# A change to a kernel

A Trainium2 kernel in raw Bass. Each change is traced through the code before it is run; then its result is given, and at the end why.

## The inputs

From the reference program:

~~~python
kernel_name = 'mk_recurrent_d2_jaxref_r8_bb9a08'
~~~

The reference program's inputs, by name, type and shape:

~~~text
L0_attn_x: float32 [2, 1024, 512]
L0_attn_w_gate: float32 [1376, 512]
L0_attn_w_up: float32 [1376, 512]
L0_attn_w_down: float32 [512, 1376]
L0_ffn_weight: float32 [512, 512]
L0_ffn_bias: float32 [512]
L1_attn_Win: float32 [64, 512]
L1_attn_bin: float32 [64]
L1_attn_ln1_w: float32 [4, 64]
L1_attn_ln1_b: float32 [4, 64]
L1_attn_phz_re: float32 [4, 64]
L1_attn_phz_im: float32 [4, 64]
L1_attn_lc_re: float32 [4, 64]
L1_attn_lc_im: float32 [4, 64]
L1_attn_sc_lin: float32 [4, 64]
L1_attn_ln2_w: float32 [4, 64]
L1_attn_ln2_b: float32 [4, 64]
L1_attn_W1: float32 [4, 256, 64]
L1_attn_b1: float32 [4, 256]
L1_attn_W2: float32 [4, 64, 256]
L1_attn_b2: float32 [4, 64]
L1_attn_lnl_w: float32 [64]
L1_attn_lnl_b: float32 [64]
L1_attn_Wout: float32 [512, 64]
L1_attn_bout: float32 [512]
L1_ffn_W: float32 [512, 512]
L1_ffn_bias: float32 [512]
L1_ffn_A: float32 [16, 16, 512]
L1_ffn_Bf: float32 [16, 512, 16]
L1_ffn_coeffs: float32 [16]
L1_ffn_scales: float32 [16]
~~~

## The kernel

This version passes the check below. Parts that the changes do not touch are left out, as marked.

~~~python
from contextlib import ExitStack
import concourse.bass as bass
from concourse import mybir
F32 = mybir.dt.float32
F32R = mybir.dt.float32r
I32 = mybir.dt.int32
I8 = mybir.dt.int8
ALU = mybir.AluOpType
ACT = mybir.ActivationFunctionType
AX_X = mybir.AxisListType.X
P = 128
EPS = 1e-5
TOKENS, HID, INNER = 2048, 512, 1376
KH = HID // P
TILES = TOKENS // P
PAIRS = TILES // 2
# ... lines 17 to 19 left out
LOADED = 2 * (PAIRS - 2)
# ... lines 21 to 31 left out
A_STEPS = 2 + 2 + 3 * (STEPS - 1) + 1
PICKS = 11
WARM = 18
N_CONST = 5 + 2 * (STEPS + 1) + 8
BATCH, SEQ, DIM, DFF, DEPTH, VOCAB = 2, 1024, 64, 256, 4, 512
NB = 512
HALVES = SEQ // NB
PER_HALF = TILES // HALVES
FINE_BITS, COARSE_BITS = 5, 4
FINE, COARSE = 2 ** FINE_BITS, 2 ** COARSE_BITS
# ... lines 42 to 47 left out
N_START = N_RAD + 10
N_DOUBLING = 15
N_POWERS = 2 + FINE_BITS * N_DOUBLING
N_SMALL = N_START + N_POWERS + 2 + COARSE_BITS * N_DOUBLING
PHASES = 2 * DEPTH + 2
SPLIT = 4
PRODUCTS = 3 * KH
GATES = (2, 7, 5, 8, 2, 2)
def settled(engine, passed):
    engine.sem_inc(passed, 1)
def mixture_kernel(nc, x, wg_t, wu_t, wd_t, tern_w, ffn_bias, win_t, cols, last_cols, b1_cols,
# ... lines 59 to 64 left out
    with ExitStack() as ctx:
# ... lines 66 to 69 left out
        pool_passed, act_passed, dve_passed = sem("pool_passed"), sem("act_passed"), sem("dve_passed")
        ps_a = psum("ps_a", [P, 3, NB])
        ps_b = psum("ps_b", [P, 3, NB])
        ps_t = psum("ps_t", [P, 2, NB])
# ... lines 74 to 102 left out
        small = over_weights(4, DEPTH * FINE).rearrange("p j (l n) -> p j l n", n=FINE)
# ... lines 104 to 128 left out
        x1_ready = sem("x1_ready")
# ... lines 130 to 145 left out
        tb = sem("tb")
# ... lines 147 to 154 left out
        def norm2_eps(dve, t0, t1):
# ... lines 156 to 161 left out
            dve.tensor_scalar(v, v, EPS, None, ALU.add).then_inc(eps2, 1)
# ... lines 163 to 176 left out
        def tables_start(pool):
# ... lines 178 to 183 left out
            def run(*instructions):
                n[0] += len(instructions)
                for ins in instructions:
                    ins.then_inc(tb, 1)
                pool.wait_ge(tb, n[0])
# ... lines 189 to 204 left out
        def tables_powers(pool, half, first, last):
            n = [N_START + half * N_POWERS + (2 + N_DOUBLING * first if first else 0)]
            def run(*instructions):
                n[0] += len(instructions)
                for ins in instructions:
                    ins.then_inc(tb, 1)
                pool.wait_ge(tb, n[0])
            def tt(o, a, b, op):
                return pool.tensor_tensor(o, a, b, op)
            z = small[:, 2 * half:2 * half + 2, :, :]
            t0, t1, t2, t3 = (e_t[:, j, :] for j in range(4))
            e_re, e_im = e_c[:, 0, :], e_c[:, 1, :]
            if first == 0:
                run(pool.memset(z[:, 0, :, 0:1], 1.0), pool.memset(z[:, 1, :, 0:1], 0.0))
            for w in (2 ** j for j in range(first, last)):
                br, bi = (e.rearrange("p (l o) -> p l o", o=1).to_broadcast([P, DEPTH, w]) for e in (e_re, e_im))
                q = [tmp[:, j, :, 0:w] for j in range(4)]
                zr, zi = z[:, 0, :, 0:w], z[:, 1, :, 0:w]
                run(tt(q[0], zr, br, ALU.mult), tt(q[1], zi, bi, ALU.mult),
                    tt(q[2], zr, bi, ALU.mult), tt(q[3], zi, br, ALU.mult),
                    tt(t0, e_re, e_re, ALU.mult), tt(t1, e_im, e_im, ALU.mult), tt(t2, e_re, e_im, ALU.mult))
                run(tt(z[:, 0, :, w:2 * w], q[0], q[1], ALU.subtract),
                    tt(z[:, 1, :, w:2 * w], q[2], q[3], ALU.add),
                    tt(e_re, t0, t1, ALU.subtract), tt(e_im, t2, t2, ALU.add), tt(t3, t0, t1, ALU.add))
                run(pool.tensor_scalar(t3, t3, -1.0, 2.0, ALU.mult, ALU.add))
                run(tt(e_re, e_re, t3, ALU.mult), tt(e_im, e_im, t3, ALU.mult))
            assert n[0] == N_START + half * N_POWERS + 2 + N_DOUBLING * last
        with ExitStack() as actx:
# ... lines 233 to 250 left out
            gate2 = sb("gate2", [P, 2, HID])
# ... lines 252 to 269 left out
            pick = sb("pick", [P, 2, 8])
# ... lines 271 to 283 left out
            one = sb("one", [P, 1])
        with ExitStack() as bctx:
# ... lines 286 to 291 left out
            row_f = sb("row_f", [P, 2, HID])
            rot = sb("rot", [P, DEPTH, 2, NB])
            tbig = sb("tbig", [P, NB])
            w2 = sb("w2", [P, DEPTH * 2, DIM])
# ... lines 296 to 299 left out
            row_r = sb("row_r", [P, 2, HID], F32R)
# ... lines 301 to 311 left out
        wd_l = sem("wd_l")
# ... lines 313 to 339 left out
        candlow_ready = sem("candlow_ready")
# ... lines 341 to 349 left out
        mask_ready = sem("mask_ready")
# ... lines 351 to 354 left out
        down_out = sem("down_out")
# ... lines 356 to 360 left out
        units = []
# ... lines 362 to 364 left out
        N_GU = len(units)
# ... lines 366 to 371 left out
        def flag_sums(t):
            return ps_t[:, 0, t:t + 1]
        def flags(t):
            return ps_t[0:1, 0, t:t + 1]
        def slot_of(u):
            return (0, 1, 2, 3, 4, 6, 0, 1, 5, 4, 0, 1, 5, 0)[u]
        def slot_ap(u):
            _, rows, hi, _, parts = units[u]
            buf = (m_buf[:, 0, :], m_buf[:, 1, :], k_buf[:, 0, :], k_buf[:, 1, :], s_buf[:, 1, :],
                   xres[:].rearrange("p t h -> p (t h)"), wide[:])[slot_of(u)]
# ... lines 382 to 387 stand in the diff
            return [sem(f"{name}{c}") for c in range(HALVES)]
        last_in = sem("last_in")
        rows_in = sem("rows_in")
        rows_zero = sem("rows_zero")
        rows_hi = sem("rows_hi")
        rows_lo = sem("rows_lo")
# ... lines 394 to 406 left out
        w2_s = sem("w2_s")
        w2_in = sem("w2_in")
        bc_ps = sem("bc_ps")
        bc_s = sem("bc_s")
# ... lines 411 to 456 left out
        def feeding(phase):
            return (phase - 1) // 2, (phase - 1) % 2
# ... lines 459 to 463 left out
            return bankg[m % 2] if m < 4 else (bankx + bankg)[m % 4]
        TOKEN_BANK = (0, 1, 2, 3, 4, 5, 0, 1, 4, 5, 0, 6, 4, 5, 0, 6)
# ... lines 466 to 472 stand in the diff
        def taken(i):
# ... lines 474 to 479 stand in the diff
            def load_x(dst, done, p):
                sp.dma_start(dst[:, :, 0:HID].rearrange("q (n t) h -> q n t h", n=1),
                             x_pairs[:, bass.ds(p, 1), :, :]).then_inc(done, 16)
            sp.dma_start(xin[:, 0, :], x[0:P, :]).then_inc(x_first, 16)
            sp.dma_start(slot_ap(0), units[0][0]).then_inc(w_in[slot_of(0)], 16)
            sp.dma_start(xin[:, 1, :], x[P:2 * P, :]).then_inc(x_in, 16)
            for u in range(1, len(units)):
                prev = [v for v in range(u) if slot_of(v) == slot_of(u)]
                if prev:
# ... lines 489 to 495 stand in the diff
                    for t in range(2):
                        sp.dma_start(stage[:, 2 * t:2 * t + 2, :],
                                     tern_w[2 * P * t:2 * P * (t + 1), :].rearrange("(k p) n -> p k n", p=P)
                                     ).then_inc(tern_in, 16)
                if u == N_GU:
# ... lines 501 to 504 left out
            def second_layer():
                sp.wait_ge(gate_done, TILES)
# ... lines 507 to 513 left out
                sp.wait_ge(up_done, TILES)
                for i in range(3):
                    load_x1_group(sp, ORDER[i])
                sp.dma_start(win, win_t.rearrange("(k p) d -> p k d", p=P)).then_inc(win_in, 16)
            def pair(p, first=False):
# ... lines 519 to 525 stand in the diff
                sp.wait_ge(x1_mv, 2 * p)
                sp.dma_start(x1_pairs[:, bass.ds(p - 1, 1), :, :],
                             xres[:].rearrange("q (n t) h -> q n t h", n=1)).then_inc(x1_out, 16)
            pair(1, first=True)
            with sp.Fori(2, PAIRS - 1) as p:
                pair(p)
            sp.wait_ge(x1_out, 16 * STORED)
            load_x(xres, x_res, PAIRS - 2)
            second_layer()
            sp.wait_ge(x1_ready, 2 * (PAIRS - 1))
            load_x(xres, x_res, PAIRS - 1)
            sp.wait_ge(rows_zero, 1)
            for n, src in enumerate((f1_bias, bout)):
                for r in range(0, P if n else DIM, 32):
                    sp.dma_start(row_f[r:r + 1, n, :], src.rearrange("(o n) -> o n", o=1)).then_inc(rows_in, 16)
            sp.wait_ge(mask_ready, TILES)
            sp.dma_start(w2[:], w2_t.rearrange("l (m p) d -> p (l m) d", p=P)).then_inc(w2_in, 16)
            sp.dma_start(b1_c[:], b1_cols).then_inc(last_in, 16)
            sp.wait_ge(zt_psum, 2 * NG * PAIRS)
# ... lines 545 to 549 left out
            for m, t in enumerate(ORDERED):
                done = o_pool if on_pool(m) else o_dve
                sp.wait_ge(done, m // 2 + 1)
                sp.dma_start(out[t * P:(t + 1) * P, :], x1_row(t)).then_inc(o_out, 16)
            sp.wait_ge(o_out, 16 * TILES)
        @block.gpsimd
        def _(pool):
# ... lines 557 to 574 left out
            def residual(p, t, resident=False):
                if t == 0:
                    pool.wait_ge(x_res, 16 * p)
# ... lines 578 to 596 stand in the diff
                    residual(p, t)
            made = [0]
# ... lines 599 to 602 left out
            pool.wait_ge(gate_done, TILES)
# ... lines 604 to 617 left out
            for k in range(ER // P):
                pool.tensor_scalar(f_b[:, k, :], f_b[:, k, :], f_w[:, 0, k:k + 1], 0.0,
                                   ALU.mult, ALU.add).then_inc(fold_b, 1)
            tables_powers(pool, 0, 0, 2)
            pool.wait_ge(up_done, TILES)
            residual(PAIRS - 1, 0, resident=True)
            tables_powers(pool, 0, 2, 4)
# ... lines 625 to 649 stand in the diff
            def turn_real(l, c):
                pool.wait_ge(cv_wi[c], l + 1)
                settled(pool, pool_passed)
                pool.tensor_tensor(w_re[:, cs(c)], y[:, cs(c)], rot[:, l, 0, :], ALU.mult).then_inc(cv_wr[c], 1)
            def back_imaginary(l, c):
                pool.wait_ge(cv_ui[c], l + 1)
                pool.tensor_tensor(w_im[:, cs(c)], u_im[:, cs(c)], rot[:, l, 1, :], ALU.mult).then_inc(cv_b[c], 1)
            def last_sum(m):
                if on_pool(m):
                    t = ORDERED[m]
                    pool.wait_ge(o_used, m + 1)
                    pool.tensor_tensor(x1_row(t), g2[:, slot(t), :], x1_row(t), ALU.add).then_inc(o_pool, 1)
# ... lines 662 to 672 stand in the diff
            back_imaginary(0, 0)
            pool.wait_ge(h_ready[0], 2)
            tables_some(6, 9)
            for phase in range(1, PHASES):
                l, c = mixing(phase)
                k, d = feeding(phase)
                feeds = phase < PHASES - 1
# ... lines 680 to 694 left out
        def _(act):
            def split_hi(u):
                act.wait_ge(w_in[slot_of(u)], 16 * loads_before(u))
                act.activation(units[u][2], slot_ap(u), ACT.Copy).then_inc(w_hi, 1)
            def xt_high(p, t):
# ... lines 700 to 702 left out
                act.activation(xt_hi[:, t, :], ps_t[:, t, :], ACT.Copy).then_inc(xt_h, 1)
            def tern_copy(k):
                act.wait_ge(t_tr, k + 1)
                act.activation(q_t[:, k, :], ps_t[:, k % 2, :], ACT.Copy).then_inc(t_cp, 1)
# ... lines 707 to 717 left out
            split_hi(1)
            split_hi(2)
            split_hi(3)
            xt_high(0, 1)
            for u in range(4, N_GU - 1):
                split_hi(u)
            def silu_keys(p, t, wait_free):
                act.wait_ge(gate_done, 2 * p + t + 1)
# ... lines 726 to 732 stand in the diff
                               ACT.Silu).then_inc(s_ready, 1)
                if not wait_free and t == 0:
                    split_hi(N_GU - 1)
# ... lines 736 to 738 left out
            def search_start(p):
                done = A_STEPS * p
# ... lines 741 to 744 left out
                act.wait_ge(act_step, done + 2)
            def search(p, n):
                done = A_STEPS * p + (2 if n == 0 else 4 + 3 * (n - 1))
# ... lines 748 to 750 left out
                act.wait_ge(act_step, done + 1)
                if n == 0:
                    act.activation(c, below[:, 1:2], ACT.Identity, bias=c,
                                   scale=width_a[:, 0:1]).then_inc(act_step, 1)
                    act.wait_ge(act_step, done + 2)
# ... lines 756 to 762 left out
                act.wait_ge(act_step, done + 2)
                act.activation(cand[:, 1:2], side[:], ACT.Identity, bias=c,
                               scale=width_a[:, n:n + 1]).then_inc(act_step, 1)
                act.wait_ge(act_step, done + 3)
# ... lines 767 to 782 left out
            def gate_silu(p):
                for t in range(2):
                    act.wait_ge(q_biased, 2 * p + t + 1)
                    act.activation(gate2[:, t, :], gate2[:, t, :], ACT.Silu).then_inc(g_ready, 1)
            def pair(p, back, ahead, first=False, begun=0):
                for t in range(2):
                    silu_keys(p, t, not first)
                    if t == 0:
                        for i in range(begun):
                            zt_high(p, i)
                    if first and t == 0:
# ... lines 794 to 801 stand in the diff
                    if first:
                        if n == 0:
                            for k in range(2, KH):
# ... lines 805 to 813 stand in the diff
                        zt_high(p, n)
                    if begun and n in (2, 3, 4):
# ... lines 816 to 837 left out
            def take_tile(i):
                act.wait_ge(down_done, covered_until(i))
                act.wait_ge(xt_ps, i + 1)
                act.activation(xt[:, i, :], token_bank(i), ACT.Copy).then_inc(xt_a, 1)
# ... lines 842 to 855 left out
            def gate_hi(k):
                t = ORDERED[k]
                i = slot(t)
                act.wait_ge(down_done, LAST_DOWN)
                act.wait_ge(xt_v if takes_on_vector(i) else xt_a, taken(i))
                act.activation(xs_hi[:, k % SPLIT, :, :], xt[:, i, :].rearrange("p (k n) -> p k n", k=KH),
                               ACT.Copy).then_inc(xs_h, 1)
# ... lines 863 to 879 left out
            zt_high(PAIRS, 5)
            take_tile(0)
            take_tile(2)
            for k in range(2, KH):
                weights_high(k)
            act.wait_ge(tb, N_RAD)
            act.activation(rho[:], rad, ACT.Tanh).then_inc(rho_s, 1)
            act.wait_ge(mk, N_MK)
# ... lines 888 to 907 stand in the diff
                k, d = feeding(phase)
                feeds = phase < PHASES - 1
                q, n = 2 * l, 2 * k + 1
                splits = l < DEPTH and 2 * phase + 2 < TILES
# ... lines 912 to 915 left out
                if phase < PHASES - 1:
# ... lines 917 to 932 left out
        def _(dve):
            def split_lo(u):
                dve.wait_ge(w_hi, u + 1)
                dve.tensor_tensor(units[u][3], slot_ap(u), units[u][2].bitcast(F32),
                                  ALU.subtract).then_inc(w_lo, 1)
            def xt_low(p, t):
                dve.wait_ge(xt_h, 2 * p + t + 1)
                dve.tensor_tensor(xt_lo[:, t, :], ps_t[:, t, :], xt_hi[:, t, :].bitcast(F32),
                                  ALU.subtract).then_inc(xt_l, 1)
            def norm_stats(p):
                dve.wait_ge(x_in, 16 * (p + 1))
                for t in range(2):
                    dve.bn_stats(stats[:, t, :], xin[:, t, :]).then_inc(ln_st, 1)
                for t in range(2):
                    dve.wait_ge(ln_st, 2 * p + t + 1)
                    settled(dve, dve_passed)
                    dve.bn_aggr(mv[:, t, :], stats[:, t, :]).then_inc(ln_mv, 1)
                dve.wait_ge(ln_mv, 2 * p + 2)
                dve.tensor_scalar(var_eps[:], mv[:, :, 1], EPS, None, ALU.add).then_inc(ln_ve, 1)
            def norm_apply(p):
                dve.wait_ge(ln_rs, p + 1)
                for t in range(2):
                    dve.tensor_scalar(xin[:, t, :], xin[:, t, :], mv[:, t, 0:1], rstd[:, t:t + 1],
                                      ALU.subtract, ALU.mult).then_inc(xn_ready, 1)
            for t, loaded, made in ((0, x_first, ve_first), (1, x_in, ln_ve)):
# ... lines 958 to 963 left out
                dve.tensor_scalar(var_eps[:, t:t + 1], mv[:, t, 1:2], EPS, None, ALU.add).then_inc(made, 1)
                if t == 0:
                    dve.wait_ge(rs_first, 1)
                    dve.tensor_scalar(xin[:, 0, :], xin[:, 0, :], mv[:, 0, 0:1], rstd[:, 0:1],
                                      ALU.subtract, ALU.mult).then_inc(xn_ready, 1)
# ... lines 969 to 972 left out
            dve.tensor_scalar(xin[:, 1, :], xin[:, 1, :], mv[:, 1, 0:1], rstd[:, 1:2],
                              ALU.subtract, ALU.mult).then_inc(xn_ready, 1)
# ... lines 975 to 977 left out
            for u in range(4, N_GU):
                split_lo(u)
            def ternary_thresholds():
                dve.wait_ge(t_mag, KH)
                dve.tensor_scalar(thr, mags, 1.0 / HID, TERNARY, ALU.mult, ALU.mult).then_inc(t_thr, 1)
                dve.wait_ge(t_thr, 1)
                dve.tensor_scalar(thr_neg, thr, -1.0, None, ALU.mult).then_inc(t_thr, 1)
# ... lines 985 to 991 stand in the diff
                dve.wait_ge(t_neg, k + 1)
                dve.scalar_tensor_tensor(out=w, in0=w, scalar=thr[:, k:k + 1], in1=neg,
                                         op0=ALU.is_gt, op1=ALU.subtract).then_inc(t_q, 1)
            def product(p, t):
                dve.wait_ge(up_done, 2 * p + t + 1)
                dve.wait_ge(k_ready, 2 * p + t + 1)
                dve.tensor_tensor(s_buf[:, t, :], s_buf[:, t, :],
                                  ps_b[:].rearrange("p a n -> p (a n)")[:, 0:INNER],
                                  ALU.mult).then_inc(z_ready, 1)
# ... lines 1001 to 1005 left out
            def halve(p, n):
# ... lines 1007 to 1010 left out
                if n == STEPS - 1:
                    dve.tensor_copy(cand_low[:], c).then_inc(candlow_ready, 1)
                elif n:
                    dve.tensor_tensor(cand_low[:], c, width_d[:, n + 1:n + 2],
                                      ALU.subtract).then_inc(candlow_ready, 1)
                dve.tensor_scalar(junk_d[:], k_buf[:, 0, :], c, -float(DROP),
                                  ALU.is_lt, ALU.add, accum_out=e).then_inc(cnt_dve, 1)
                dve.wait_ge(cnt_dve, STEPS * p + n + 1)
                if n == 0:
                    dve.wait_ge(wid_ready, p + 1)
                    dve.scalar_tensor_tensor(out=c, in0=e, scalar=width_d[:, 0:1], in1=c,
                                             op0=ALU.mult, op1=ALU.add).then_inc(cand_ready, 1)
# ... lines 1023 to 1026 left out
                dve.wait_ge(candlow_ready, (STEPS - 1) * p + n)
                dve.tensor_tensor(c, cand_low[:], rise[:], ALU.add).then_inc(cand_ready, 1)
# ... lines 1029 to 1045 left out
            def choose(p, t):
                done = [PICKS * (2 * p + t)]
                def step(ins):
                    done[0] = done[0] + 1
                    ins.then_inc(picked, 1)
                    dve.wait_ge(picked, done[0])
# ... lines 1052 to 1068 left out
            def mask(p, t):
# ... lines 1070 to 1077 left out
                dve.scalar_tensor_tensor(out=m_buf[:, t, 0:INNER], in0=k_buf[:, t, :],
                                         scalar=tau[:, t:t + 1], in1=s_buf[:, t, :],
                                         op0=ALU.is_gt, op1=ALU.mult).then_inc(mask_ready, 1)
# ... lines 1081 to 1116 left out
            def zt_low(p, i):
# ... lines 1118 to 1120 left out
                dve.tensor_tensor(zt_lo[:, c0 * P:c1 * P], ps_t[:, i % 2, 0:(c1 - c0) * P],
                                  zt_hi[:, c0 * P:c1 * P].bitcast(F32), ALU.subtract).then_inc(zt_l, 1)
            def down_gate(p, t):
                dve.wait_ge(down_done, 2 * NG * (p - 1) + NG * (t + 1))
                dve.wait_ge(g_ready, 2 * (p - 1) + t + 1)
                dve.tensor_tensor(gate2[:, t, :], ps_a[:, t, :], gate2[:, t, :],
                                  ALU.mult).then_inc(down_out, 1)
            def q_bias(p, t, back):
                dve.wait_ge(q_done, 2 * p + t + 1)
                if back:
                    dve.wait_ge(x1_ready, 2 * (p - 1) + t + 1)
                dve.tensor_tensor(gate2[:, t, :], ps_b[:, t, :], bias_b[:], ALU.add).then_inc(q_biased, 1)
# ... lines 1133 to 1147 stand in the diff
                halve(0, 5)
                xt_low(1, 1)
                halve(0, 6)
# ... lines 1151 to 1157 stand in the diff
                largest_under(0, 1, False)
                zt_low(1, 0)
                choose(0, 1)
                product(1, 0)
# ... lines 1162 to 1167 left out
            def add_weights(k):
                dve.wait_ge(full, k + 1)
                dve.tensor_tensor(f_wt[:, k, :], bankf[k % 2], f_wt[:, k, :], ALU.add).then_inc(free, 1)
            def weights_low(k):
                dve.wait_ge(weff_h, k + 1)
                dve.tensor_tensor(weff_lo[:, k, :], f_wt[:, k, :], weff_hi[:, k, :].bitcast(F32),
                                  ALU.subtract).then_inc(weff_l, 1)
            def sum_stats(p, resident=False):
                rows = [x1[:, 2 * (p - 1) + t, :] if resident else xres[:, t, :] for t in range(2)]
                for t in range(2):
                    dve.wait_ge(x1_ready, 2 * (p - 1) + t + 1)
# ... lines 1179 to 1237 left out
            def last_pair(p):
# ... lines 1239 to 1257 left out
                sum_stats(p, resident=True)
# ... lines 1259 to 1262 left out
            with dve.Fori(2, PAIRS - 1) as p:
                pair(p)
            last_pair(PAIRS - 1)
            def take_tile(i):
# ... lines 1267 to 1276 stand in the diff
            def variance(q, c):
                dve.wait_ge(ln_var[c], q + 1)
                dve.tensor_scalar(lnv[:, c, :], bank2[c][:, 0:8], EPS, None, ALU.add).then_inc(ln_v[c], 1)
            def widen(q, c):
                dve.wait_ge(ln_r[c], q + 1)
                dve.tensor_copy(sq[:, cs(c)].rearrange("p (t d) -> p t d", d=DIM),
                                lnr[:, c, :].rearrange("p (t o) -> p t o", o=1).to_broadcast([P, 8, DIM])
# ... lines 1284 to 1292 left out
            def turn_imaginary(l, c):
                dve.wait_ge(tb, N_SMALL + 6 * l + 6)
                dve.wait_ge(ln_o[c], 2 * l + 1)
                dve.tensor_tensor(w_im[:, cs(c)], y[:, cs(c)], rot[:, l, 1, :], ALU.mult).then_inc(cv_wi[c], 1)
            def scan(l, c, imaginary):
                w, u, ready, done = (w_im, u_im, cv_wi, cv_ui) if imaginary else (w_re, u_re, cv_wr, cv_ur)
# ... lines 1299 to 1301 left out
                if c == 0:
                    first = u0[:, j, l:l + 1]
                else:
                    dve.wait_ge(cy, 2 * l + 2)
                    first = carry[:, j:j + 1]
                dve.tensor_tensor_scan(u[:, cs(c)], decays(c).to_broadcast([P, NB]), w[:, cs(c)],
                                       first, ALU.mult, ALU.add).then_inc(done[c], 1)
            def turn_back(l, c):
                dve.wait_ge(cv_ur[c], l + 1)
                dve.scalar_tensor_tensor(out=w_re[:, cs(c)], in0=u_re[:, cs(c)], scalar=pcol(l, C_SCL),
                                         in1=rot[:, l, 0, :], op0=ALU.mult, op1=ALU.mult).then_inc(cv_a[c], 1)
            def add_real(l, c):
                dve.wait_ge(cv_a[c], l + 1)
                dve.tensor_tensor(h[:, cs(c)], h[:, cs(c)], w_re[:, cs(c)], ALU.add).then_inc(cv_ab[c], 1)
            def hand_over(l):
# ... lines 1317 to 1322 left out
                dve.scalar_tensor_tensor(out=carry[:, 0:1], in0=b, scalar=im, in1=part[:, 0:1],
                                         op0=ALU.mult, op1=ALU.add).then_inc(cy, 1)
                dve.scalar_tensor_tensor(out=carry[:, 1:2], in0=b, scalar=re, in1=part[:, 1:2],
                                         op0=ALU.mult, op1=ALU.subtract).then_inc(cy, 1)
            def into_h(l, c):
                dve.wait_ge(cv_ab[c], l + 1)
                dve.wait_ge(cv_b[c], l + 1)
                dve.scalar_tensor_tensor(out=h[:, cs(c)], in0=w_im[:, cs(c)], scalar=pcol(l, C_SCL),
                                         in1=h[:, cs(c)], op0=ALU.mult, op1=ALU.add).then_inc(h_ready[c], 1)
            def fed(l, c):
                dve.wait_ge(ff_2[c], l + 1)
                dve.scalar_tensor_tensor(out=h[:, cs(c)], in0=bank1[c], scalar=bias_c[:, l:l + 1],
                                         in1=h[:, cs(c)], op0=ALU.add, op1=ALU.add).then_inc(h_ready[c], 1)
            def residual(m):
                if not on_pool(m):
                    t = ORDERED[m]
                    dve.wait_ge(o_used, m + 1)
                    dve.tensor_tensor(x1_row(t), g2[:, slot(t), :], x1_row(t), ALU.add).then_inc(o_dve, 1)
# ... lines 1341 to 1344 left out
            def gate_lo(k):
                t = ORDERED[k]
                dve.wait_ge(xs_h, k + 1)
                dve.tensor_tensor(xs_lo[:, k % SPLIT, :, :], xt[:, slot(t), :].rearrange("p (k n) -> p k n", k=KH),
                                  xs_hi[:, k % SPLIT, :, :].bitcast(F32), ALU.subtract).then_inc(xs_l, 1)
            def weight_means(w, at, n, loaded, count, done):
                mean = off[:, at:at + n]
                dve.wait_ge(loaded, count)
                dve.tensor_reduce(mean, w, AX_X, ALU.add).then_inc(done, 1)
                dve.wait_ge(done, 1)
                dve.tensor_scalar(mean, mean, -1.0 / DIM, None, ALU.mult).then_inc(done, 1)
            def take_means(w, at, n, done):
                mean = off[:, at:at + n]
                dve.wait_ge(done, 2)
                dve.tensor_tensor(w, w, mean.rearrange("p (n o) -> p n o", o=1).to_broadcast([P, n, DIM]),
                                  ALU.add).then_inc(done, 1)
            def token_stats(j):
                t = TILES - 2 + j
                dve.wait_ge(x1_ready, t + 1)
                dve.bn_stats(stats2[:, j, :], x1_row(t)).then_inc(x1_bn, 1)
            def token_means():
                for j in range(2):
                    t = TILES - 2 + j
                    dve.wait_ge(x1_bn, t + 1)
                    dve.bn_aggr(x1[:, t, HID:ROW], stats2[:, j, :]).then_inc(x1_mv, 1)
            weight_means(win, 0, KH, win_in, 16, win_s)
            take_means(win, 0, KH, win_s)
            take_tile(1)
            zt_low(PAIRS, 5)
            for k in range(2):
                weights_low(k)
# ... lines 1376 to 1408 stand in the diff
                feeds = 0 < phase < PHASES - 1
                q, n = 2 * l, 2 * k + 1
                if phase == PHASES - 1:
                    output(4)
                    output(5)
                if phase:
                    variance(q, c)
                    if l < DEPTH:
# ... lines 1417 to 1421 left out
                    if phase == PHASES - 1:
                        residual(3)
# ... lines 1424 to 1427 left out
                    if l < DEPTH:
                        decay(l, c)
                    if feeds:
# ... lines 1431 to 1436 stand in the diff
                    scan(l, c, True)
                    scan(l, c, False)
# ... lines 1439 to 1452 left out
                else:
                    residual(5)
                    residual(7)
                    for m in range(PER_HALF, TILES):
                        output(m)
                        if m > PER_HALF:
                            residual(m - 1)
# ... lines 1460 to 1465 stand in the diff
                pe.wait_ge(xn_ready, 2 * p + t + 1)
                for k in range(KH):
                    last = pe.transpose(ps_t[:, t, k * P:(k + 1) * P], xin[:, t, k * P:(k + 1) * P], ident[:])
# ... lines 1469 to 1475 stand in the diff
                    for n, (xs, ws) in enumerate(((xh, hi), (xh, lo), (xl, hi))):
                        if first and n < 2:
                            pe.wait_ge(w_lo if n else w_hi, unit0 + k + 1)
                        elif first and k == 0:
# ... lines 1480 to 1483 left out
                last.then_inc(done, 1)
            def zt_transpose(p, i):
                n = 2 * NG * (p - 1) + i
                t, (c0, c1) = i // NG, GROUPS[i % NG]
                pe.wait_ge(mask_ready, 2 * (p - 1) + t + 1)
# ... lines 1489 to 1496 left out
                if not (isinstance(n, int) and n < 2):
                    pe.wait_ge(zt_l, n - 1)
                for c in range(c0, c1):
                    last = pe.transpose(ps_t[:, i % 2, (c - c0) * P:(c - c0 + 1) * P],
                                        m_buf[:, t, c * P:(c + 1) * P], ident[:])
                last.then_inc(zt_psum, 1)
            def down(p, i):
# ... lines 1504 to 1510 stand in the diff
                    zl = zt_lo[0:rows, c * P:(c + 1) * P]
                    for n, (zs, ws) in enumerate(((zh, wd_hi), (zh, wd_lo), (zl, wd_hi))):
# ... lines 1513 to 1548 left out
            def flag(p, t):
# ... lines 1550 to 1552 left out
                pe.matmul(flag_sums(t), one[:].to_broadcast([P, P]), bad[:, t:t + 1], start=True, stop=True).then_inc(bad_sum, 1)
# ... lines 1554 to 1563 left out
            def up_project(p, t, between=None, at=2):
                if t == 1:
                    pe.wait_ge(z_ready, 2 * p + 1)
                elif not (isinstance(p, int) and p == 0):
                    pe.wait_ge(q_biased, 2 * p)
                project(p, t, wu_hi, wu_lo, ps_b, up_done, KH, between, at)
            def tern_transpose(k):
                pe.wait_ge(t_q, KH)
                if k < 2:
                    pe.wait_ge(xt_l, k + 1)
                else:
                    pe.wait_ge(t_cp, k - 1)
                for o in range(KH):
                    last = pe.transpose(ps_t[:, k % 2, o * P:(o + 1) * P],
                                        stage[:, o, k * P:(k + 1) * P], ident[:])
                last.then_inc(t_tr, 1)
            def first_pair():
# ... lines 1581 to 1589 stand in the diff
                pe.wait_ge(z_ready, 2)
                for t in range(2):
                    ternary(0, t)
            def second_pair():
                gate_project(1, 0)
                up_project(1, 0, lambda: flag(0, 0))
# ... lines 1596 to 1650 left out
            def tokens(i):
                if i in (0, 1):
                    pe.wait_ge(q_biased, TILES)
                elif i in (2, 3):
                    pe.wait_ge(free, KH)
                elif i in (4, 5):
                    pe.wait_ge(zt_l, LAST_DOWN - 5 + i)
                elif i == PER_HALF + 3:
                    pe.wait_ge(down_out, TILES)
                held = [j for j in range(i) if TOKEN_BANK[j] == TOKEN_BANK[i]]
                if held:
                    pe.wait_ge(xt_v if takes_on_vector(held[-1]) else xt_a, taken(held[-1]))
                pe.wait_ge(xn_s, i + 1)
                for k in range(KH):
                    last = pe.transpose(token_bank(i)[:, k * P:(k + 1) * P], xn_tile(i)[:, k * P:(k + 1) * P],
                                        ident[:])
                last.then_inc(xt_ps, 1)
# ... lines 1668 to 1675 left out
            def project_in(c):
                pe.wait_ge(win_s, 3)
                last_take = (c + 1) * PER_HALF - 1
                pe.wait_ge(xt_a, sum(not takes_on_vector(i) for i in range(last_take + 1)))
                pe.wait_ge(xt_v, sum(takes_on_vector(i) for i in range(last_take + 1)))
                if c == 0:
                    pe.wait_ge(down_out, TILES - 1)
# ... lines 1683 to 1692 left out
            def variances(q, c):
                if q == 0 and c == 0:
                    pe.wait_ge(bc_s, 1)
# ... lines 1696 to 1701 left out
            def spread(q, c):
                pe.wait_ge(ln_w[c], q + 1)
                for j in range(4):
                    last = pe.transpose(bank2[c][:, j * P:(j + 1) * P],
                                        sq[:, c * NB + j * P:c * NB + (j + 1) * P], ident[:])
                last.then_inc(ln_bc[c], 1)
            def gate_step(i):
                k, n = i // (PRODUCTS + 1), i % (PRODUCTS + 1)
                if n == PRODUCTS:
                    pe.wait_ge(rows_lo, 3)
                    pe.matmul(bankg[k % 2], ones_r[:], row_r[:, 0, :], start=False, stop=True).then_inc(g_full, 1)
# ... lines 1713 to 1748 left out
            steps = iter(range(TILES * (PRODUCTS + 1)))
            def gates(n):
                for _ in range(n):
                    gate_step(next(steps))
# ... lines 1753 to 1759 left out
            for i in range(4, 6):
                tokens(i)
            center_biases()
            for i in range(6, PER_HALF):
                tokens(i)
            down(last, 5)
            project_in(0)
# ... lines 1767 to 1780 stand in the diff
                feeds = phase < PHASES - 1
                fill = GATES if l < DEPTH else (0,) * len(GATES)
                q, n = 2 * l, 2 * k + 1
                if feeds:
                    center_rows(n, d)
                    gates(fill[0])
# ... lines 1787 to 1794 left out
                    if phase == 1:
                        pe.wait_ge(last_in, 16 * N_LAST)
                        pe.wait_ge(w2_s, 3)
# ... lines 1798 to 1800 left out
                    if l == DEPTH:
                        pe.wait_ge(g_done, TILES)
# ... lines 1803 to 1811 left out
                else:
                    pe.wait_ge(f_free, FF * DEPTH)
# ... lines 1814 to 1832 left out
    data = {
        "x": a["L0_attn_x"].reshape(TOKENS, HID),
        "wg_t": t("L0_attn_w_gate"), "wu_t": t("L0_attn_w_up"), "wd_t": t("L0_attn_w_down"),
        "tern_w": a["L0_ffn_weight"], "ffn_bias": a["L0_ffn_bias"],
        "win_t": t("L1_attn_Win"),
        "cols": np.stack([l1(n) for n in per_layer], axis=1).transpose(2, 0, 1).reshape(DIM, DEPTH * NPAR),
# ... lines 1839 to 1862 left out
~~~

## The check

Each version is built for the chip and then run in the instruction-level simulator with its race detector on. The run must end, and the outputs must be finite and agree with the reference within bounds. A version can fail by a data race, a semaphore race, a deadlock, NaN or inf, wrong values, a read of memory that it has not written, or a refusal by the build. The simulator fills memory that was never written with NaN and refuses most reads of bytes that still belong to an earlier tile.

## Change 1, to the kernel above

~~~diff
--- before.py
+++ after.py
@@ -382,6 +382,9 @@
             n = HID * (parts or 1) if u >= N_GU else INNER
             ap = buf[0:rows, 0:n]
             return ap.rearrange("p (c n) -> p c n", c=parts) if parts else ap
+        def lows_through(u):
+            return sum(units[v][4] or 1 for v in range(N_GU, u + 1))
+        N_LOW = lows_through(len(units) - 1)
         def loads_before(u):
             return sum(slot_of(v) == slot_of(u) for v in range(u + 1))
         def by_half(name):
@@ -466,7 +469,7 @@
         def token_bank(i):
             return ([bank2[1]] + bankg + [bank2[0]] + bankx + [bank1[1]])[TOKEN_BANK[i]]
         def takes_on_vector(i):
-            return i % 2 == 1 if i < PER_HALF else i < PER_HALF + 4
+            return i in (1, 3) if i < PER_HALF else i < PER_HALF + 4
         LAST_DOWN = 2 * NG * PAIRS
         def covered_until(i):
             return LAST_DOWN - 2 if i < 4 else LAST_DOWN - 1 if i < 8 else LAST_DOWN
@@ -474,6 +477,22 @@
             return sum(takes_on_vector(j) == takes_on_vector(i) for j in range(i + 1))
         def sc(c, j):
             return slice(c * NB + j * P, c * NB + (j + 1) * P)
+        def tables(engine, passed, l, first, last):
+            done = [N_SMALL + 6 * l + first]
+            def pick(j, fine):
+                v = small[:, j, l, 0:FINE if fine else COARSE]
+                v = v.rearrange("p (o n) -> p o n" if fine else "p (n o) -> p n o", o=1)
+                return v.to_broadcast([P, COARSE, FINE])
+            fr, fi, cr, ci = pick(0, True), pick(1, True), pick(2, False), pick(3, False)
+            co, si, t = (v.rearrange("p (a b) -> p a b", b=FINE)
+                         for v in (rot[:, l, 0, :], rot[:, l, 1, :], tbig[:]))
+            steps = ((t, ci, fi, ALU.mult), (co, cr, fr, ALU.mult), (co, co, t, ALU.subtract),
+                     (t, ci, fr, ALU.mult), (si, cr, fi, ALU.mult), (si, si, t, ALU.add))
+            for o, a, b, op in steps[first:last]:
+                engine.wait_ge(tb, done[0])
+                settled(engine, passed)
+                engine.tensor_tensor(o, a, b, op).then_inc(tb, 1)
+                done[0] += 1
         block = ctx.enter_context(nc.Block())
         @block.sync
         def _(sp):
@@ -489,7 +508,7 @@
                     if prev[-1] < N_GU:
                         sp.wait_ge(w_lo, prev[-1] + 1)
                     else:
-                        sp.wait_ge(wd_l, prev[-1] - N_GU + 1)
+                        sp.wait_ge(wd_l, lows_through(prev[-1]))
                     sp.wait_ge(w_hi, prev[-1] + 1)
                 sp.dma_start(slot_ap(u), units[u][0]).then_inc(w_in[slot_of(u)], 16)
                 if u == N_GU - 1:
@@ -519,7 +538,7 @@
                 sp.wait_ge(xt_psum, 2 * p + 2)
                 load_x(xin, x_in, p + 1)
                 if first:
-                    sp.wait_ge(wd_l, len(units) - N_GU)
+                    sp.wait_ge(wd_l, N_LOW)
                 else:
                     sp.wait_ge(x1_out, 16 * (p - 1))
                 load_x(xres, x_res, p - 1)
@@ -578,19 +597,30 @@
                 pool.wait_ge(down_out, 2 * (p - 1) + t + 1)
                 row = x1_row(2 * (p - 1) + t) if resident else xres[:, t, 0:HID]
                 pool.tensor_tensor(row, xres[:, t, 0:HID], gate2[:, t, :], ALU.add).then_inc(x1_ready, 1)
-            def down_low(u):
+            def down_low(u, j=None):
+                low, staged, high = units[u][3], slot_ap(u), units[u][2]
+                if j is not None:
+                    low, staged, high = low[:, j, :], staged[:, j, :], high[:, j, :]
                 pool.wait_ge(w_hi, u + 1)
-                pool.tensor_tensor(units[u][3], slot_ap(u), units[u][2].bitcast(F32),
-                                   ALU.subtract).then_inc(wd_l, 1)
+                pool.tensor_tensor(low, staged, high.bitcast(F32), ALU.subtract).then_inc(wd_l, 1)
+            def beside_count(n):
+                pool.wait_ge(candlow_ready, n)
             pool.wait_ge(ve_first, 1)
             pool.tensor_tensor(rstd[:, 0:1], var_eps[:, 0:1], expo[:, 0:1], ALU.pow).then_inc(rs_first, 1)
             pool.wait_ge(ln_ve, 1)
             pool.tensor_tensor(rstd[:, 1:2], var_eps[:, 1:2], expo[:, 0:1], ALU.pow).then_inc(ln_rs, 1)
-            for u in range(N_GU, N_GU + 4):
-                down_low(u)
+            for u in range(N_GU, N_GU + 2):
+                for j in range(2):
+                    down_low(u, j)
             root(1)
-            for u in range(N_GU + 4, len(units)):
-                down_low(u)
+            for u in range(N_GU + 2, N_GU + 4):
+                for j in range(2):
+                    beside_count(2 * (u - N_GU - 2) + j + 1)
+                    down_low(u, j)
+            for j in range(2):
+                beside_count(5 + j)
+                down_low(N_GU + 4, j)
+            down_low(N_GU + 5)
             with pool.Fori(1, PAIRS - 1) as p:
                 root(p + 1)
                 for t in range(2):
@@ -625,25 +655,9 @@
             residual(PAIRS - 1, 1, resident=True)
             norm2_root(pool, 1, 0, LOADED, expo[:])
             tables_powers(pool, 0, 4, FINE_BITS)
-            tables_powers(pool, 1, 0, COARSE_BITS)
             pool.wait_ge(q_done, TILES)
             pool.memset(row_f[:], 0.0).then_inc(rows_zero, 1)
-            def tables(l, first, last):
-                done = [N_SMALL + 6 * l + first]
-                def pick(j, fine):
-                    v = small[:, j, l, 0:FINE if fine else COARSE]
-                    v = v.rearrange("p (o n) -> p o n" if fine else "p (n o) -> p n o", o=1)
-                    return v.to_broadcast([P, COARSE, FINE])
-                fr, fi, cr, ci = pick(0, True), pick(1, True), pick(2, False), pick(3, False)
-                co, si, t = (v.rearrange("p (a b) -> p a b", b=FINE)
-                             for v in (rot[:, l, 0, :], rot[:, l, 1, :], tbig[:]))
-                steps = ((t, ci, fi, ALU.mult), (co, cr, fr, ALU.mult), (co, co, t, ALU.subtract),
-                         (t, ci, fr, ALU.mult), (si, cr, fi, ALU.mult), (si, si, t, ALU.add))
-                for o, a, b, op in steps[first:last]:
-                    pool.wait_ge(tb, done[0])
-                    settled(pool, pool_passed)
-                    pool.tensor_tensor(o, a, b, op).then_inc(tb, 1)
-                    done[0] += 1
+            tables_powers(pool, 1, 0, COARSE_BITS)
             def second_root(q, c):
                 pool.wait_ge(ln_v[c], q + 1)
                 pool.tensor_tensor(lnr[:, c, :], lnv[:, c, :], expo2, ALU.pow).then_inc(ln_r[c], 1)
@@ -662,11 +676,15 @@
             def tables_some(first, last):
                 for n in range(first, last):
                     if n < 6 * DEPTH:
-                        tables(n // 6, n % 6, n % 6 + 1)
-            pool.wait_ge(mask_ready, TILES)
-            tables_some(0, 6)
-            for t in range(2):
-                residual(PAIRS, t, resident=True)
+                        tables(pool, pool_passed, n // 6, n % 6, n % 6 + 1)
+            def rows_low(r):
+                pool.wait_ge(rows_hi, 1)
+                pool.tensor_tensor(row_r[r:r + 1, :, :], row_f[r:r + 1, :, :],
+                                   row_r[r:r + 1, :, :].bitcast(F32), ALU.subtract).then_inc(rows_lo, 1)
+            residual(PAIRS, 0, resident=True)
+            rows_low(32)
+            rows_low(96)
+            residual(PAIRS, 1, resident=True)
             norm2_root(pool, 2, LOADED, TILES, expo2[:, 0:TILES - LOADED])
             second_root(0, 0)
             turn_real(0, 0)
@@ -726,7 +744,7 @@
                 if wait_free:
                     act.wait_ge(mask_ready, 2 * p + t - 1)
                 elif t:
-                    act.wait_ge(wd_l, 2)
+                    act.wait_ge(wd_l, lows_through(N_GU + 1))
                 else:
                     act.wait_ge(w_lo, 4)
                 act.activation(s_buf[:, t, :], ps_a[:].rearrange("p a n -> p (a n)")[:, 0:INNER],
@@ -794,8 +812,9 @@
                         ternary_mags()
                         for u in range(N_GU, N_GU + 4):
                             split_hi(u)
-                        for k in range(2):
-                            tern_copy(k)
+                if first:
+                    for k in range(2):
+                        tern_copy(k)
                 search_start(p)
                 for n in range(STEPS):
                     search(p, n)
@@ -805,9 +824,9 @@
                                 tern_copy(k)
                         if n in (2, 3):
                             xt_high(p + 1, n - 2)
-                        if n in (1, 4):
-                            split_hi(N_GU + 4 + n // 4)
-                        if n == 5:
+                        if n in (1, 3):
+                            split_hi(N_GU + 4 + n // 3)
+                        if n == 4:
                             at_most_first(p)
                         continue
                     if back and not begun and n < 5:
@@ -888,20 +907,19 @@
             act.activation(ones_r[:], ones, ACT.Copy).then_inc(rows_lo, 1)
             act.wait_ge(rows_in, 16 * 6)
             act.activation(row_r[:], row_f[:], ACT.Copy).then_inc(rows_hi, 1)
-            take_tile(4)
-            take_tile(6)
+            for i in range(4, PER_HALF):
+                take_tile(i)
             for k in range(2):
                 gate_hi(k)
             squares(0, 0)
+            for k in range(2, 4):
+                gate_hi(k)
             for m in range(LOADED, TILES):
                 norm2_apply(act, 2, m)
-            for i in range(PER_HALF + 4, TILES - 1):
-                take_tile(i)
             act.wait_ge(par_in, 16 * 4)
             norm_out(0, 0, ACT.Silu, pcol(0, C_L1W), pcol(0, C_L1B))
-            take_tile(TILES - 1)
-            for k in range(2, 4):
-                gate_hi(k)
+            for i in range(LOADED, TILES):
+                take_tile(i)
             gate(0)
             for phase in range(1, PHASES):
                 l, c = mixing(phase)
@@ -985,7 +1003,7 @@
                 dve.wait_ge(t_thr, 2)
             def ternary_values(k):
                 w = stage[:, k, :]
-                neg = gate2[:, k % 2, :]
+                neg = ps_t[:, k % 2, :]
                 if k >= 2:
                     dve.wait_ge(t_q, k - 1)
                 dve.tensor_scalar(neg, w, thr_neg[:, k:k + 1], None, ALU.is_lt).then_inc(t_neg, 1)
@@ -1133,15 +1151,15 @@
             def first_pair():
                 bracket(0)
                 halve(0, 0)
+                product(0, 0)
                 ternary_thresholds()
                 for k in range(KH):
                     ternary_values(k)
-                product(0, 0)
+                norm_stats(1)
                 halve(0, 1)
+                norm_apply(1)
                 halve(0, 2)
-                norm_stats(1)
                 halve(0, 3)
-                norm_apply(1)
                 product(0, 1)
                 halve(0, 4)
                 xt_low(1, 0)
@@ -1151,7 +1169,7 @@
                 dve.wait_ge(bias_in, 16)
                 for t in range(2):
                     q_bias(0, t, False)
-                dve.wait_ge(wd_l, len(units) - N_GU)
+                dve.wait_ge(wd_l, N_LOW)
                 largest_under(0, 0, False)
                 choose(0, 0)
                 mask(0, 0)
@@ -1267,10 +1285,6 @@
                 dve.wait_ge(down_done, covered_until(i))
                 dve.wait_ge(xt_ps, i + 1)
                 dve.tensor_copy(xt[:, i, :], token_bank(i)).then_inc(xt_v, 1)
-            def rows_low(r):
-                dve.wait_ge(rows_hi, 1)
-                dve.tensor_tensor(row_r[r:r + 1, :, :], row_f[r:r + 1, :, :],
-                                  row_r[r:r + 1, :, :].bitcast(F32), ALU.subtract).then_inc(rows_lo, 1)
             def h_in(c):
                 dve.wait_ge(h_ps[c], 1)
                 dve.tensor_scalar(h[:, cs(c)], bank1[c], bias_c[:, DEPTH:], None, ALU.add).then_inc(h_ready[c], 1)
@@ -1376,33 +1390,27 @@
             take_tile(3)
             for k in range(2, KH):
                 weights_low(k)
-            token_stats(0)
             dve.wait_ge(bc_ps, 1)
             dve.tensor_copy(bias_c[:], bank2[0][:, 0:DEPTH + 1]).then_inc(bc_s, 1)
-            rows_low(32)
-            take_tile(5)
-            take_tile(7)
-            rows_low(96)
+            tables(dve, dve_passed, 0, 0, 6)
             down_gate(PAIRS, 1)
-            for k in range(2):
-                gate_lo(k)
+            token_stats(0)
+            dve.wait_ge(bc_s, 1)
+            h_in(0)
             token_stats(1)
             token_means()
             norm2_eps(dve, LOADED, TILES)
-            dve.wait_ge(bc_s, 1)
-            h_in(0)
             take_tile(PER_HALF)
+            variance(0, 0)
             norm2_negated(dve, 2, LOADED, TILES)
-            take_tile(PER_HALF + 1)
-            variance(0, 0)
-            for i in range(PER_HALF + 2, PER_HALF + 4):
+            for i in range(PER_HALF + 1, PER_HALF + 3):
                 take_tile(i)
             widen(0, 0)
-            weight_means(w2[:], KH, 2 * DEPTH, w2_in, 16, w2_s)
+            take_tile(PER_HALF + 3)
             normed(0, 0)
             dve.wait_ge(rho_s, 1)
             decay(0, 0)
-            take_means(w2[:], KH, 2 * DEPTH, w2_s)
+            gate_lo(0)
             for phase in range(PHASES):
                 l, c = mixing(phase)
                 k, d = feeding(phase)
@@ -1431,6 +1439,8 @@
                         widen(n, d)
                 if l < DEPTH:
                     turn_imaginary(l, c)
+                if phase == 0:
+                    gate_lo(1)
                 if feeds:
                     normed(n, d)
                 if l < DEPTH:
@@ -1460,6 +1470,8 @@
                     residual(TILES - 1)
                 if phase == 0:
                     h_in(1)
+                    weight_means(w2[:], KH, 2 * DEPTH, w2_in, 16, w2_s)
+                    take_means(w2[:], KH, 2 * DEPTH, w2_s)
         @block.tensor
         def _(pe):
             def x_transpose(p, t):
@@ -1469,7 +1481,10 @@
                 last.then_inc(xt_psum, 1)
             def project(p, t, hi, lo, bank, done, unit0, between=None, at=2):
                 for k in range(KH):
-                    if k == at and between is not None:
+                    if isinstance(between, dict):
+                        if k in between:
+                            between[k]()
+                    elif k == at and between is not None:
                         between()
                     first = isinstance(p, int) and p == 0 and t == 0
                     xh, xl = xt_hi[:, t, k * P:(k + 1) * P], xt_lo[:, t, k * P:(k + 1) * P]
@@ -1504,7 +1519,7 @@
                 t, (c0, c1) = i // NG, GROUPS[i % NG]
                 pe.wait_ge(zt_l, 2 * NG * (p - 1) + i + 1)
                 if isinstance(p, int) and p == 1:
-                    pe.wait_ge(wd_l, len(units) - N_GU)
+                    pe.wait_ge(wd_l, N_LOW)
                 for c in range(c0, c1):
                     rows = min(P, INNER - c * P)
                     zh = zt_hi[0:rows, c * P:(c + 1) * P]
@@ -1581,9 +1596,8 @@
                 gate_project(0, 0, lambda: x_transpose(0, 1))
                 up_project(0, 0)
                 gate_project(0, 1)
-                tern_transpose(0)
-                tern_transpose(1)
-                up_project(0, 1, lambda: [tern_transpose(k) for k in range(2, KH)])
+                up_project(0, 1, {1: lambda: [tern_transpose(k) for k in range(2)],
+                                  3: lambda: [tern_transpose(k) for k in range(2, KH)]})
                 pe.wait_ge(t_cp, KH)
                 for t in range(2):
                     x_transpose(1, t)
@@ -1767,14 +1781,16 @@
             for i in range(PER_HALF, PER_HALF + 4):
                 tokens(i)
             variances(0, 0)
-            gates(6)
-            for i in range(PER_HALF + 4, TILES - 1):
+            gates(2 * KH)
+            spread(0, 0)
+            for i in range(LOADED, LOADED + 2):
                 tokens(i)
-            spread(0, 0)
-            gates(7)
-            tokens(TILES - 1)
+            gates(KH + 1)
+            for i in range(LOADED + 2, TILES):
+                tokens(i)
+            gates(4)
             project_in(1)
-            gates(PRODUCTS + 1)
+            gates(9)
             for phase in range(1, PHASES):
                 l, c = mixing(phase)
                 k, d = feeding(phase)
~~~

### Trace

1. Hunks in order.
- H1: `lows_through`, `N_LOW`: new counts for `wd_l`.
- H2: `takes_on_vector`: tiles 5, 7 move to ScalarE (`xt_a`, `xt_v`).
- H3: `tables` hoisted, takes an engine (`tb`, `small`, `rot`, `tbig`).
- H4, H5: sp waits on `wd_l` recounted.
- H6: `down_low` split per part, `beside_count` on `candlow_ready`.
- H7: pool `row_f` memset before `tables_powers(pool, 1, ...)`.
- H8: `rows_low` moves to pool; `pool.wait_ge(mask_ready, TILES)` and `tables_some(0, 6)` removed.
- H9 to H11: act `wd_l` count; `tern_copy(0..1)` after both `silu_keys`; `split_hi`, `at_most_first` earlier.
- H12: act tail reordered (`take_tile`, `gate_hi`).
- H13: `neg` moves from `gate2` to `ps_t[:, k % 2, :]`.
- H14, H15: dve `first_pair` reordered; `N_LOW`.
- H16 to H19: dve tail runs `tables(dve, ...)`; `gate_lo`, `w2` means moved.
- H20 to H23: pe dict `between`; `N_LOW`; `tern_transpose` at k=1, 3; tail reordered.

2. `wd_l` counts. `slot_of` has 14 entries and the last unit is `N_GU + 5`, so N_GU = 8. Pool increments: units 8 to 12 twice each, unit 13 once: 11. `N_LOW` equals 11 if those units have parts 2,2,2,2,2 and 1 or none; the unit list (lines 362 to 371) is left out. Eleven 128-row chunks cover INNER = 1376, which agrees. `lows_through(9)` = 4 frees slot 5. For u=10 (slot 0, prev 6) the wait is on `w_lo`; u=12 waits `lows_through(8)` = 2; u=13 waits `lows_through(10)` = 6. Consistent.

3. Does `beside_count` close a cycle? `halve(0, n)` increments `candlow_ready` for n ≥ 1, so value m arrives at `halve(0, m)`. Pool needs 1 to 6 (u=10: 1,2; u=11: 3,4; u=12: 5,6). Dve reaches `halve(0, 6)` before `wait_ge(wd_l, N_LOW)`. Before it: `norm_apply(1)` needs `root(1)`, which pool runs after units 8, 9 with no `beside_count`; `product(0, 1)` needs `silu_keys(0, 1)`, which needs `wd_l` 4. `xt_low(1, 0)` after `halve(0, 4)` needs act `xt_high(1, 0)` at n=2, after `split_hi(12)` at n=1, whose load needs `wd_l` 2: free. `xt_low(1, 1)` needs `xt_high(1, 1)` at n=3, issued before `split_hi(13)`. `split_hi(13)` needs `wd_l` 6, i.e. candlow 2. No cycle in the printed lines. `halve` waits `(STEPS-1)*p + n` on its own increments.

4. `neg` in PSUM: legality. `tensor_scalar` writes fp32 into PSUM, a 4-byte dtype; `scalar_tensor_tensor` takes `in0=w` from SBUF and `in1=neg` from PSUM: one PSUM tensor input, which the Trainium skill, PSUM — Partial Sum Buffer, allows. Width NB = 512 = HID.

5. `neg` in PSUM: earlier accesses. Banks `ps_t[:, 0]`, `ps_t[:, 1]` last held `x_transpose(0, 0/1)`, read by act `xt_high` and dve `xt_low`. `xt_low(0, t)` waits `xt_h`, which follows the transpose. `product(0, 0)` now precedes and waits `up_done` 1; the first up projection uses `xt_lo[:, 0]` after a wait in left-out lines 1480 to 1483. For bank 1 the reader `xt_low(0, 1)` is on dve itself, in left-out lines 975 to 977. Is its read complete before the write of `neg` k=1? Between them: `split_lo(4..7)`, `dve.wait_ge(t_thr, 1)`, `t_thr 2`, `t_neg 1`, waits on later instructions of the same in-order engine. `xt_low(0,1)` itself ran after `xt_h` 2, so act's reads of both banks are complete. Closed by `dve.wait_ge(t_thr, 2)`.

6. `neg` reuse and later writers. k=2 waits `t_q` 1, k=3 waits `t_q` 2 before overwriting. `tern_transpose` starts with `pe.wait_ge(t_q, KH)`, so PE writes `ps_t` only after all four reads. `flag` and `x_transpose(1, t)` come later on PE. No overlap.

7. Cycle through `tern_transpose`? PE: `up_project(0, 1)` waits `z_ready` 1 (`product(0,0)`), k=1 waits `t_q` 4, needing `t_mag` (act after `silu_keys(0,0)`). k=3 waits `t_cp` 1, 2: act copies after `silu_keys(0,1)`, which needs `gate_done` 2 (earlier on PE) and `wd_l` 4; `split_hi(8..11)` loads need `w_hi`, `w_lo` of earlier units and, after unit 8, `xt_psum` 2 (earlier on PE). `product(0,0)` now precedes `ternary_thresholds`; it needs `k_ready` 1, made in left-out lines. Transposes go to `ps_t`, not the open `ps_b` groups.

8. `tb` with two incrementers. Dve waits `tb ≥ N_SMALL`, reached only by pool's last `run`; each step waits the previous. Pool makes no `tb` increment until `tables(pool, 1, 0..)`, which waits `N_SMALL + 6`. Every wait has one meeting increment. Act waits `N_RAD`, earlier. `tbig` reuse by pool is ordered by that wait.

9. The removed `wait_ge(mask_ready, TILES)`. It guarded `rot`/`tbig` (bctx) against actx buffers they may alias. Dve now writes them after its own masks, with many own waits between, and after `bc_ps` 1. Pool's `residual(PAIRS, 0)` waits `down_out` 15, behind dve's masks. Which buffers alias `rot` is left out; `take_tile(3)` waits `down_done` LAST_DOWN−2, later than the old guard.

10. `rows_low` on pool: SBUF operands, start partitions 32 and 96, F32R output as in `down_low`. It waits `rows_hi` 1, after act's copy, after `rows_in` 96. The two calls touch different partitions. `rows_lo` reaches 3 from act plus two pool increments; PE's printed wait is 3. Cycle? `rows_hi` needs `mk`, `take_tile(2)`, sp's `rows_in`, none printed as needing pool's later work; `down_gate(PAIRS, 0)` placement is left out. The earlier memset still follows `q_done`.

11. Tail counts. Vector tiles 1,3,8,9,10,11; act 0,2,4,5,6,7,12..15, each taken in ascending order, so `taken` matches. LOADED = 12. `project_in(0)`: `xt_a` 6, `xt_v` 2. Banks: tile 6 waits tile 0, 7 waits 1, 8 waits 4, 9 waits 5, 10 waits 6, 11 is bank 6 (`bank1[1]`), 12..15 wait 8..11. Gate steps 8+5+4+9 = 26 = 6+7+13.

12. Tail cycle? Act: tiles 4..7, `gate_hi(0,1)`, `squares(0,0)`, `gate_hi(2,3)`, norm, `norm_out`, tiles 12..15. PE `gates(8)` before `spread(0,0)` covers k=0, steps 0 to 7; `gate_lo(0)` now comes after `normed(0,0)`, which needs `spread`. Do steps 0 to 7 wait `xs_l`? The gate step body is left out; 2·KH = 8 fits the products using only the high part, with low products at steps 8 to 11 after `spread`. Steps 8 to 12 then need `gate_lo(0)`, after `normed` and `decay`; `decay`'s waits are left out. Steps 13 to 16 precede `project_in(1)`; steps 21+ need `gate_lo(1)`, after `turn_imaginary(0,0)`, needing `ln_o` from `norm_out`, which precedes act's takes. `h_in(1)` follows later. PE tokens 8..11 precede `variances`; tile 10 waits act tile 6 only. Dve tile 11 after `widen` waits `xt_ps` 12, already issued.

13. `w2` means: wait `w2_in` 16; `w2_s` 3 gates PE in phase 1, and dve's end of phase 0 needs only `h_ps[1]`. `h_in(0)` keeps `bc_s` 1. `token_stats(0)` waits `x1_ready` 15.

14. Weighing. No fault follows from the printed lines. The riskiest new access is the PSUM write of `neg`, closed by `dve.wait_ge(t_thr, 2)` before and `pe.wait_ge(t_q, KH)` after; aliasing of `rot` and the `xs_l` wait remain unseen. The forecast is a pass.

Verdict before the run: it passes the check (chance of passing: 66 in 100).

### Result

The version failed with a data race.

~~~text
RaceCondition: Serialization hazard (Pool instruction with Q7 core 2 reading SBUF partitions 32-47 then Pool instruction with Q7 core 0 reading SBUF partitions 32-47): the earlier instruction is Pool instruction #241 and engine Pool is only synchronized with Pool instructions through #240 when the current instruction issues; two Q7 cores both reading, or both writing, the same 16 SBUF partitions at the same time can corrupt data and hang the Pool engine (seen on trn2 hardware). Make the Pool engine wait for the earlier instruction's completion before it issues the current one.
Earlier instruction:
I-533 :  PL TensorTensor wait:S[down_out]>=15 out=[dt.float32@arena_set+16830:[[17920, 128], [1, 512]]] in=[dt.float32@xres_set:[[1028, 128], [1, 512]], dt.float32@gate2_set:[[1024, 128], [1, 512]]] op=AluOpType.add  update:S[x1_ready]++1
Current instruction:
I-535 :  PL TensorTensor wait:S[rows_hi]>=1 out=[dt.float32r@row_r_set+32768:[[1024, 1], [1, 1024]]] in=[dt.float32@row_f_set+32768:[[1024, 1], [1, 1024]], dt.float32@row_r_set+32768:[[1024, 1], [1, 1024]]] op=AluOpType.subtract  update:S[rows_lo]++1
~~~

## Trying a fix

Earlier I-533, Pool #241, is `residual(PAIRS, 0, resident=True)`: it waits `down_out` 15 and starts at partition 0, so core 2 reads partitions 32-47. Current I-535 is `rows_low(32)`: its operands start at partition 32, so core 0 takes them. `rows_low` waits only `rows_hi` 1, from ScalarE, and Pool is synchronized only through #240. The change set this off by placing `rows_low` on Pool between the residuals. The same slip follows: `rows_low(96)` puts partition 96 on core 0, then `residual(PAIRS, 1, resident=True)` puts it on core 6. Pool must wait for completion at both switches. Tile 14 raises `x1_ready` to `TILES - 1`; ScalarE's `ones_r` copy and two `rows_low` calls raise `rows_lo` to 3. Waiting between the calls keeps the new order.

~~~diff
--- before.py
+++ after.py
@@ -683,6 +683,8 @@
                                    row_r[r:r + 1, :, :].bitcast(F32), ALU.subtract).then_inc(rows_lo, 1)
             residual(PAIRS, 0, resident=True)
+            pool.wait_ge(x1_ready, TILES - 1)
             rows_low(32)
             rows_low(96)
+            pool.wait_ge(rows_lo, 3)
             residual(PAIRS, 1, resident=True)
             norm2_root(pool, 2, LOADED, TILES, expo2[:, 0:TILES - LOADED])
~~~

Count 15 covers the first residual, and count 3 covers both row subtractions, so neither core switch overlaps. The sixteenth `x1_ready` increment comes after its wait. ScalarE issues the `ones_r` copy before the `rows_hi` copy that `rows_low` already needs, so the second wait adds no new cycle. The two `rows_low` calls both use core 0 on different partitions. The main risk is a fault later in the reordered tail, such as the unseen waits of `gate_step` or `decay`. Chance of passing: 77 in 100.

The patched version passed the check.

The run confirms that the two waits remove the hazard at both switches in simulation; the patched version was not run on a chip. No run tested the `rows_lo` wait alone, though the same core rule calls for it. `rows_low` stays on Pool, as the change intended. Given up is the overlap of neighbouring Pool instructions across Q7 cores at those two points.

## Why change 1 failed

The deciding rule comes from the message: two Q7 cores that both read, or both write, the same 16 partitions at once can corrupt data and hang the engine, as seen on trn2. The Trainium skill, GPSIMD Engine Reference, adds that consecutive Pool instructions are no barrier between cores. Before the change `rows_low` ran on VectorE and involved no Q7 core.

The trace in hindsight. Step 10 went wrong. On overlap it said only "The two calls touch different partitions." That is true, but it compares the two `rows_low` calls with each other and leaves out their Pool neighbours, the two residuals. The printed code showed a 128-partition instruction followed by `row_r[r:r + 1, :, :]` starting at partition 32, with no wait on `x1_ready` between them.

Step 9 visited the first residual but only for aliasing. Step 14's "No fault follows from the printed lines" is false, since the printed lines show this one. Step 14 then ranked the PSUM write of `neg` as riskiest; the repair leaves that write as it is, and the patched version passes.

Steps 5 and 12 rested on left-out lines for `xt_low(0, 1)` and the `xs_l` wait. The counts that decide steps 2 and 11 (11; 6, 2 and 26) agree with the printed lines. Step 2 misnames a slot, without effect on the result: the wait for `lows_through(N_GU + 1)` = 4 guards `s_buf[:, 1, :]`, which is slot 4 and holds unit 9, whereas slot 5 is `xres`.

To carry over. When a compute instruction is moved onto the Pool queue, or its neighbours there change, count the Q7 cores from the start partition of each operand. Where different cores would both read, or both write, the same 16 partitions in two Pool instructions, check that Pool has waited for the earlier one's completion before it issues the later one, even if the tensors differ.
